# A change to a kernel

A Trainium2 kernel in raw Bass. Each change is traced through the code before it is run; then its result is given, and at the end why.

## The inputs

From the reference program:

~~~python
kernel_name = 'mk_recurrent_d2_jaxref_r8_1112e0'
~~~

The reference program's inputs, by name, type and shape:

~~~text
L0_attn_x: float32 [16, 256, 128]
L0_attn_W_qkv: float32 [384, 128]
L0_attn_W_out: float32 [128, 128]
L0_attn_b_out: float32 [128]
L0_ffn_gate_w: float32 [128, 8]
L0_ffn_w1: float32 [8, 128, 64]
L0_ffn_b1: float32 [8, 64]
L0_ffn_w2: float32 [8, 64, 128]
L0_ffn_b2: float32 [8, 128]
L1_attn_theta_K: float32 [128, 128]
L1_attn_theta_V: float32 [128, 128]
L1_attn_theta_Q: float32 [128, 128]
L1_attn_W0: float32 [128, 128]
L1_attn_b0: float32 [128]
L1_ffn_Wg: float32 [128, 8]
L1_ffn_W1: float32 [8, 128, 512]
L1_ffn_b1: float32 [8, 512]
L1_ffn_W2: float32 [8, 512, 128]
L1_ffn_b2: float32 [8, 128]
~~~

## The kernel

This version passes the check below. Parts that the changes do not touch are left out, as marked.

~~~python
from contextlib import ExitStack
import concourse.bass as bass
from concourse import mybir
F32 = mybir.dt.float32
BF16 = mybir.dt.bfloat16
I32 = mybir.dt.int32
U32 = mybir.dt.uint32
ALU = mybir.AluOpType
ACT = mybir.ActivationFunctionType
AX = mybir.AxisListType
P = 128
LN_EPS = 1e-5
ATT_EPS = 1e-6
NORM_EPS = 1e-9
LR = 0.01
RSQRT_SEED = 0x5F3759DF
EXP_FLOOR = -87.0
HUGE = float(1 << 60)
TILES = 4
LEVELS = 7
BASE = 16
FIRST = BASE.bit_length() - 1
BLOCKS = P // BASE
DIAG = BASE * (BASE + 1)
TILE_ROOM = BLOCKS * BASE * (P + 1)
NEWTON = 3
HALVES = 2
UNIT = HALVES * P
RING = 4
ROW = P + 2
COL_ID, COL_W = P, P + 1
CHOICES = 2
ENDS = ((0, 1), (1, 2), (2, 4), (4, 6), (6, 7), (7, 8))
YBUFS = 4
SLOT = P // TILES
PARTS = 3
XBUFS = 5
HALF = P // 2
GATES_LAG = 2
FIRST_IDLE = 12
IDLE = 2
WIDE = (0, 1, 6, 7)
FIRST_X = 2
ROOTS_TO = {0: 1, 1: 3, 3: 8}
ORDER = (
# ... lines 46 to 94 left out
def two_block_kernel(nc, x, W_qkv, W_out, b_out, gate_w, w1_0, b1_0, w2_0, b2_0,
                     theta_K, theta_V, theta_Q, W0, b0, Wg, W1, b1, W2, b2, out):
    seqs, seq_len, D = x.shape
    E = gate_w.shape[1]
    HID0 = E * w1_0.shape[2]
    F = W1.shape[2]
# ... lines 101 to 104 left out
    JF = F // P
    HT = E * JF
    tokens = n_tiles * P
    REGION = tokens + UNIT
    MIN_UNITS = 3
    FIRST_UNITS = 1
    FIRST_ALL = FIRST_UNITS * E
    FILLINGS = 2 + RING
    GROUP_SENDS = 16 * CHOICES * TILES
    GW = TILES * P
    RATE = 2.0 * LR / D
    x_rows = x.rearrange("s (h p) d -> p (s h) d", p=P)
    out_rows = out.rearrange("s (h p) d -> p (s h) d", p=P)
    routed = nc.dram_tensor("routed", (E * REGION, ROW), F32, kind="Internal").ap()
    results = nc.dram_tensor("results", (CHOICES * tokens + (FILLINGS + YBUFS) * UNIT, D), F32, kind="Internal").ap()
    n_room = nc.dram_tensor("n_room", (TILES, TILE_ROOM), F32, kind="Internal").ap()
    inv_room = nc.dram_tensor("inv_room", (2, TILES, TILE_ROOM), F32, kind="Internal").ap()
    def whole_rows(room):
        return room[..., 0:P * P]
    def diagonal_blocks(room):
        return (room.rearrange("t (b x) -> (t b) x", b=BLOCKS)[:, 0:BASE * P]
                .rearrange("n (r c) -> n r c", c=P)[:, :, 0:BASE])
    ctx = ExitStack()
    with ctx:
        def sb(name, shape, dt=F32):
            return ctx.enter_context(nc.sbuf_tensor(name, shape, dt))
        def banks(name):
            return ctx.enter_context(nc.psum_tensor(name, [P, 2, 512], F32))
        def sem(name):
            return ctx.enter_context(nc.semaphore(name))
        x_all = sb("x_all", [P, n_tiles, D])
        w1_all = sb("w1_all", [P, E, F])
        w2_all = sb("w2_all", [P, HT, D])
        w1_l0 = sb("w1_l0", [P, E, HID0 // E])
        w2_l0 = sb("w2_l0", [P, J0, D])
# ... lines 140 to 163 left out
        before = sb("before", [P, P], BF16)
# ... lines 165 to 188 left out
        GT = 2 * TILES
# ... lines 190 to 235 left out
        s1 = sb("s1", [P, n_tiles, D])
        ring = sb("ring", [P, RING, HALVES, ROW])
        xu = sb("xu", [P, HALVES, D])
        xuT = sb("xuT", [P, UNIT])
        h1T = sb("h1T", [P, JF, UNIT])
        yw = nat[:, 0:YBUFS * HALVES, :].rearrange("p (i a) d -> p i a d", i=YBUFS)
        yb = sb("yb", [P, HALVES, D])
        y_to = sb("y_to", [P, YBUFS, HALVES], U32)
        spare = sb("spare", [P, YBUFS, HALVES], I32)
        silu_first = sb("silu_first", [P, 1])
        y_wt = sb("y_wt", [P, HALVES])
        def mix1(first, end):
            return w1_all[:, first:end, :].rearrange("p g (t d) -> p (g t) d", d=D)
        res_lower = [w1_all[:, g, :].rearrange("p (a d) -> p a d", d=D) for g in range(groups - 1)] + [nT[0][:, :, :]]
        res_higher = [w2_all[:, g * TILES:(g + 1) * TILES, :] for g in range(groups)]
        psA, psB, psC, psD = (banks(n) for n in ("psA", "psB", "psC", "psD"))
        def rank_bank(g):
            return (psC[:, 1, GW - (TILES + 1) * E:GW] if g == groups - 1 else psA[:, 1, P:P + (TILES + 1) * E])
        def sum_ps_of(g):
            return (psD, psA, psB, psC)[(g - 1) // 2][:, (g - 1) % 2, :]
        def tiles(ps, n=TILES):
            return ps.rearrange("p (t d) -> p t d", d=P)[:, 0:n, :]
        def pairs(ps):
            return ps[:, :, :].rearrange("p b (t d) -> p b t d", t=2)
        def by_pair(m):
            return m.rearrange("p (b t) d -> p b t d", b=2)
        x_in = [sem(f"x_in{i}") for i in range(3)]
        w_nat = sem("w_nat")
        w_small = sem("w_small")
        w_gates = sem("w_gates")
        w_b2 = sem("w_b2")
        w_l0 = sem("w_l0")
        w_l1 = sem("w_l1")
        consts = sem("consts")
        ident_in = sem("ident_in")
        b2_zeroed = sem("b2_zeroed")
        b2_ready = sem("b2_ready")
        pool_order = sem("pool_order")
        prep_ps = sem("prep_ps")
        prep_sb = sem("prep_sb")
        prep_dve = sem("prep_dve")
        dve_order = sem("dve_order")
        apart = sem("apart")
        table_ready = sem("table_ready")
        fill_in = sem("fill_in")
        prefilled = sem("prefilled")
        inv_zeroed = sem("inv_zeroed")
        n_out = sem("n_out")
        n_base_in = sem("n_base_in")
        inv_out = sem("inv_out")
        inv_in = sem("inv_in")
        half_ps = sem("half_ps")
        reach_ready = sem("reach_ready")
        sum_sb = sem("sum_sb")
        lower_in = [sem(f"lower_in{g}") for g in range(groups)]
        res_in = [sem(f"res_in{g}") for g in range(groups)]
        S = {n: sem(n) for n in (
            "roots0_ready", "roots1_ready", "xn0_ready", "xt0_ps", "xt0_ready", "v0_ps", "v0_ready", "lg0_read", "k0_ps", "k0_ready", "q0_ps",
            "q0_ready", "d_ready", "th_ready", "tanh_ready", "sel0_ready", "selb_ready", "tok_ready", "weights_ready",
            "kv0_ps", "kv0_ready", "selT_ps", "selT_ready", "att_ps", "z0_ready", "s0_raw", "s0_ready",
            "hid0_ps", "hg0_ready", "y0_ps", "gg0_ready", "silu0_ready", "x1_ready", "xn1_ready",
            "xt1_ps", "xt1_ready", "res_ps", "res_ready", "lg1_read", "rank_ps", "rank_read", "slots_ready",
            "copy_sent", "rows_sent", "rows_landed",
            "kT_ps", "kT_ready", "qT_ps", "qT_ready", "n_ps", "n_ready", "qk_ps", "qk_ready",
            "cross_ps", "cross_ready", "base_ready",
            *(f"xinv{lv}_ready" for lv in range(FIRST, LEVELS - 1)),
            *(f"xinvT{lv}_ready" for lv in range(FIRST, LEVELS)),
            *(f"join{lv}_ps" for lv in range(FIRST, LEVELS)),
            *(f"p{lv}_ps" for lv in range(FIRST, LEVELS)),
            *(f"p{lv}_ready" for lv in range(FIRST, LEVELS)),
            "xt_ps",
            "u1_ps", "u1_ready", "res2_ps", "res2_ready", "u2_ps", "u2_ready", "o_ps",
            "s1_ready",
            "unit_in",
            "ring_free",
            "xu_ready", "xuT_ps", "xuT_ready",
            "hid_ps",
            "gelu_ready",
            "h1_free",
            "yb_ready",
            "yw_ready",
            *(f"y_sent{i}" for i in range(YBUFS)),
            "y_landed",
            "sum_ps", "mix_ready", "silu1_ready", "x2_ready", "x_out",
        )}
        SEEDED = {"y_landed": YBUFS, "unit_in": 1, "ring_free": RING, "h1_free": JF,
                  "gelu_ready": JF, "yw_ready": HALVES}
        def wait_on(eng, name, value):
            eng.wait_ge(S[name], value + SEEDED.get(name, 0))
        def blocks(m, lv, odd):
            return m.rearrange("p t (n a b) -> p t n a b", a=2, b=1 << lv)[:, :, :, odd, :]
        def halves(ps, lv, odd, g):
            if g in WIDE:
                return blocks(tiles(ps), lv, odd)
            return packed(ps, lv)
        def packed(ps, lv):
            return ps[:, 0:TILES * HALF].rearrange("p (t n b) -> p t n b", t=TILES, b=1 << lv)
        assert J0 == 4 and BASE == 16 and LEVELS == 7 and E == 8
        def gate_tiles(p):
            first = 0 if p < groups else TILES
            return slice(first, GT if p >= GATES_LAG else TILES)
        def first_pass(eng, work, unit_work):
            for entry in ORDER:
                g, step = entry.split(" ", 1)
                if g == "U":
                    what, *k = step.split()
                    unit_work(what, *map(int, k))
                else:
                    work(step, int(g))
        def resid_banks(g):
            return psD if g < FIRST_X else psC if g == groups - 1 else psB
        MAX_UNITS = (CHOICES * tokens) // UNIT + MIN_UNITS * E
        def unit_bounds(eng, first=0, last=E + 1):
            eng.wait_ge(table_ready, 1)
            return [eng.value_load(table[0:1, e:e + 1], min_val=FIRST_ALL, max_val=MAX_UNITS)
                    for e in range(first, last)]
        def other_units(eng, bounds, hid, out, between=lambda: None):
            for e in range(E):
                hid(bounds[e], e)
                out(bounds[e] - 1, e - 1 if e else E - 1, e)
                with eng.Fori(bounds[e] + 1, bounds[e + 1]) as u:
                    hid(u, e)
                    out(u - 1, e, e)
            between()
            out(bounds[E] - 1, E - 1, None)
        block = ctx.enter_context(nc.Block())
        @block.sync
        def _(sp):
# ... lines 364 to 386 left out
            for e in range(E):
                for n in range(MIN_UNITS):
                    at = e * REGION + n * UNIT
                    sp.dma_start(routed[at:at + UNIT, :].rearrange("(a p) d -> p a d", p=P),
                                 ring[:, n + 1 if n else e % 2, :, :]).then_inc(prefilled, 16)
            sp.sem_inc(S["unit_in"], SEEDED["unit_in"])
            def load_unit(u, row):
                wait_on(sp, "unit_in", u * 16)
                sp.sem_inc(apart, 1)
                wait_on(sp, "ring_free", u - RING + 1)
                sp.dma_start(ring[:, bass.ds(u % RING, 1), :, :].rearrange("p r a d -> p (r a) d"),
                             routed[bass.ds(row, UNIT), :].rearrange("(a p) d -> p a d", p=P)
                             ).then_inc(S["unit_in"], 16)
            def work(step, g):
                par = g % 2
                if step == "gram_n":
                    if g:
                        sp.wait_ge(n_base_in, 16 * g)
                        sp.sem_inc(apart, 1)
                    wait_on(sp, "n_ready", g + 1)
                    sp.dma_start(whole_rows(n_room).rearrange("t (p c) -> p t c", p=P), nT[par][:, :, :]
                                 ).then_inc(n_out, 16)
                elif step == "diag":
                    sp.wait_ge(n_out, 16 * (g + 1))
                    if g:
                        sp.sem_inc(apart, 1)
                        wait_on(sp, "base_ready", g)
                    sp.dma_start(n_base[:, 0:BASE * BASE].rearrange("n (r c) -> n r c", c=BASE),
                                 diagonal_blocks(n_room)).then_inc(n_base_in, 16)
                    if g == 1:
                        sp.dma_start(w1_all[:, :, :], W1.rearrange("e d f -> d e f")).then_inc(w_l1, 16)
                    elif g == 2:
                        sp.dma_start(w2_all[:, :, :], W2.rearrange("e f d -> (e f) d")
                                     .rearrange("(k p) d -> p k d", p=P)).then_inc(w_l1, 16)
                    elif g == 3:
                        sp.dma_start(b2_all[:, :, :].rearrange("p e d -> p (e d)"),
                                     b2.rearrange("(a e) d -> a (e d)", a=1).broadcast_to([P, E * D])).then_inc(w_l1, 16)
                elif step == "base":
                    if g == 0:
                        sp.wait_ge(inv_zeroed, 16)
                    else:
                        sp.wait_ge(inv_in, 16 * g)
                    sp.sem_inc(apart, 1)
                    wait_on(sp, "base_ready", g + 1)
                    for k in range(2):
                        sp.dma_start(diagonal_blocks(inv_room[k]),
                                     inv_base[:, k, 0:BASE * BASE].rearrange("n (r c) -> n r c", c=BASE)
                                     ).then_inc(inv_out, 16)
                elif step == "back":
                    sp.wait_ge(inv_out, 32 * (g + 1))
                    if g >= 2:
                        sp.sem_inc(apart, 1)
                        wait_on(sp, "u2_ps", g - 1)
                    sp.dma_start(inv[par].rearrange("p k t c -> p (k t) c"),
                                 whole_rows(inv_room).rearrange("k t (p c) -> p (k t) c", p=P)).then_inc(inv_in, 16)
# ... lines 442 to 459 left out
            for e in range(E):
                with sp.Fori(bounds[e], bounds[e + 1]) as u:
                    load_unit(u, nc.s_assert_within((u - bounds[e] + FIRST_UNITS) * UNIT + e * REGION,
                                                    e * REGION, e * REGION + tokens))
            wait_on(sp, "unit_in", bounds[E] * 16)
            sp.sem_inc(apart, 1)
            sp.sem_inc(S["unit_in"], 2 * 16)
            def load_results(c, g, to, signal):
                at = c * tokens + g * GW
                sp.dma_start(to[g], results[at:at + GW, :].rearrange("(p t) d -> p t d", t=TILES)
                             ).then_inc(signal[g], 16)
            def units_for(g, c):
                return sp.value_load(reach[0:1, 2 * g + c:2 * g + c + 1], min_val=FIRST_ALL, max_val=MAX_UNITS)
            sp.wait_ge(reach_ready, 1)
            for g in range(groups - 2):
                wait_on(sp, "y_landed", units_for(g, 0))
                sp.sem_inc(apart, 1)
                load_results(0, g, res_lower, lower_in)
            wait_on(sp, "y_landed", units_for(0, 1))
            sp.sem_inc(apart, 1)
            load_results(1, 0, res_higher, res_in)
            wait_on(sp, "y_landed", bounds[E - 1])
            sp.sem_inc(apart, 1)
            for g in range(groups - 2, groups):
                load_results(0, g, res_lower, lower_in)
            for g in range(1, groups - 1):
                wait_on(sp, "y_landed", units_for(g, 1))
                sp.sem_inc(apart, 1)
                load_results(1, g, res_higher, res_in)
            wait_on(sp, "y_landed", bounds[E])
            sp.sem_inc(apart, 1)
            load_results(1, groups - 1, res_higher, res_in)
# ... lines 492 to 497 left out
        def _(pool):
            done = [0]
            def ordered(ins):
                ins.then_inc(pool_order, 1)
                done[0] += 1
                pool.wait_ge(pool_order, done[0])
# ... lines 504 to 549 left out
            pool.affine_select(out=before[:, :], in_=before[:, :], compare_op=ALU.is_gt, fill=0.0,
                               base=0, pattern=[[1, P]], channel_multiplier=-1)
            pool.iota(spare[:, :, :], pattern=[[UNIT, YBUFS], [P, HALVES]], channel_multiplier=1,
                      base=CHOICES * tokens + FILLINGS * UNIT)
            for n in range(FILLINGS):
# ... lines 555 to 569 left out
            last.then_inc(consts, 1)
            pool.sem_inc(S["y_landed"], SEEDED["y_landed"])
            def work(step, g):
                par = g % 2
                def ready(*names):
                    for n in names:
                        wait_on(pool, n, g + 1)
                    pool.sem_inc(apart, 1)
                if step == "landed" and g:
                    pool.wait_ge(S["rows_sent"], g * GROUP_SENDS)
                    pool.sem_inc(S["rows_landed"], 1)
                elif step == "copies":
                    ready("xn1_ready")
                    pool.tensor_copy(send[par][:, 1, :, 0:D],
                                     send[par][:, 0, :, 0:D]).then_inc(S["copy_sent"], 1)
                elif step.startswith("send"):
                    t = int(step[4:])
                    if g == 0 and t == 0:
                        pool.wait_ge(prefilled, 16 * E * MIN_UNITS)
                        pool.sem_inc(apart, 1)
                    ready("copy_sent", "weights_ready", "slots_ready")
                    if t:
                        pool.wait_ge(S["rows_sent"], g * GROUP_SENDS + 16 * CHOICES * t)
                    for c in range(CHOICES):
                        pool.indirect_dma_start(
                            routed[:, :], bass.IndirectOffsetOnAxis(ap=slot[par][:, c, t:t + 1], axis=0),
                            send[par][:, c, t, :], None).then_inc(S["rows_sent"], 16)
            def send_results(u, buf):
                for a in range(HALVES):
                    wait_on(pool, "yw_ready", u * HALVES + a + 1)
                    pool.sem_inc(apart, 1)
                    pool.indirect_dma_start(
                        results[:, :], bass.IndirectOffsetOnAxis(ap=y_to[:, buf, a:a + 1], axis=0),
                        yw[:, buf, a, :], None).then_inc(S[f"y_sent{buf}"], 16)
                if not (isinstance(u, int) and u == 0):
                    pool.wait_ge(S[f"y_sent{(buf - 1) % YBUFS}"], (u - buf + (YBUFS if buf else 0)) * (16 * HALVES // YBUFS))
                    pool.sem_inc(S["y_landed"], 1)
            def unit_work(what, k=0):
                if what == "sent":
                    pool.wait_ge(S["rows_sent"], groups * GROUP_SENDS)
                    pool.sem_inc(S["rows_landed"], 1)
                elif what == "out":
                    send_results(k, k % YBUFS)
            first_pass(pool, work, unit_work)
            send_results(FIRST_ALL - 1, (FIRST_ALL - 1) % YBUFS)
            pool.wait_ge(table_ready, 1)
            rounds_end = pool.value_load(table[0:1, 2 * E + 1:2 * E + 2], min_val=FIRST_ALL,
                                         max_val=MAX_UNITS + YBUFS - 1)
            assert FIRST_ALL % YBUFS == 0
            with pool.Fori(FIRST_ALL, rounds_end, YBUFS) as u:
                for buf in range(YBUFS):
                    send_results(u + buf if buf else u, buf)
            pool.wait_ge(S[f"y_sent{YBUFS - 1}"], rounds_end * (16 * HALVES // YBUFS))
            pool.sem_inc(S["y_landed"], 1)
        def load_small(act):
            act.dma_start(b1_nat[0:HT, :], b1.rearrange("e (j p) -> (e j) p", p=P)).then_inc(w_nat, 16)
            act.dma_start(b1_nat[HT:HT + J0, :], b1_0.rearrange("e h -> (e h)")
                          .rearrange("(j p) -> j p", p=P)).then_inc(w_nat, 16)
            act.dma_start(wv_gate0[:, D:], gate_w).then_inc(w_gates, 16)
            act.dma_start(res_gate1[:, D:], Wg).then_inc(w_gates, 16)
        @block.tensor
        def _(pe):
            mm = nc.tensor.matmul
            tr = nc.tensor.transpose
            def idle_products(n, to=psC[:, 1, 0:P]):
                for _ in range(n):
                    mm(to, ident[:, :], ident[:, :], start=True, stop=True)
            pe.wait_ge(ident_in, 1)
            idle_products(FIRST_IDLE)
            pe.wait_ge(consts, 1)
            pe.wait_ge(w_nat, 16 * (8 + 2))
            for n, i in enumerate((NAT_Q, NAT_K, NAT_OUT, NAT_TK)):
                last = tr(psD[:, 0, n * P:(n + 1) * P], nat[:, i, :], ident[:, :])
            last.then_inc(prep_ps, 1)
            for n, i in enumerate((NAT_TQ, NAT_TV, NAT_W0)):
                tr(psD[:, 1, n * P:(n + 1) * P], nat[:, i, :], ident[:, :])
            tr(psD[:, 1, 3 * P:3 * P + HT + J0], b1_nat[:, :],
               ident[0:HT + J0, 0:HT + J0]).then_inc(prep_ps, 1)
            pe.sem_inc(S["h1_free"], SEEDED["h1_free"])
            def col(t):
                return slice(t * P, (t + 1) * P)
            def work(step, g):
                def ready(name, per=1, k=1):
                    wait_on(pe, name, g * per + k)
                ps_x = resid_banks(g)
                par, xT0, xT = g % 2, xnT0[g % 2], xnT1[g % XBUFS]
                if step == "idle":
                    idle_products(IDLE)
                elif step == "wv":
                    pe.wait_ge(prep_sb, 1)
                    mm(psB[:, 0, 0:P], nat[:, NAT_V, :], woutT, start=True, stop=True).then_inc(prep_ps, 1)
                elif step == "weights":
                    pe.wait_ge(prep_sb, 3)
                    mm(psC[:, 0, 0:P], nat[:, NAT_TQ, :], w0T, start=True, stop=True)
                    mm(psB[:, 1, 0:P], nat[:, NAT_TK, :], w0T, start=True, stop=True).then_inc(prep_ps, 1)
                elif step == "xt0":
                    ready("xn0_ready")
                    if g:
                        wait_on(pe, "s0_raw", g)
                    for t in range(TILES):
                        last = tr(psA[:, 0, col(t)], xn[:, t, :], ident[:, :])
                    last.then_inc(S["xt0_ps"], 1)
                elif step == "v":
                    if g == 0:
                        pe.wait_ge(w_gates, 16 * 2)
                        pe.wait_ge(prep_sb, 2)
                    ready("xt0_ready")
                    for t in range(TILES):
                        last = mm(pairs(psA)[:, t // 2, t % 2, 0:D + E], xT0[:, col(t)], wv_gate0[:, :],
                                  start=True, stop=True)
                    last.then_inc(S["v0_ps"], 1)
                elif step == "k":
                    ready("v0_ready")
# ... lines 683 to 779 left out
                elif step == "kT":
                    if g:
                        wait_on(pe, "cross_ready", g)
                    if g == groups - 1:
                        wait_on(pe, "res_ready", groups)
                        wait_on(pe, "lg1_read", groups)
                    mm(psC[:, 0, :], tkT, xT[:, :], start=True, stop=True).then_inc(S["kT_ps"], 1)
                elif step == "qT":
                    if g:
                        wait_on(pe, "qk_ready", g)
                    if g == groups - 1:
                        wait_on(pe, "rank_read", groups)
                    mm(psC[:, 1, :], tqT, xT[:, :], start=True, stop=True).then_inc(S["qT_ps"], 1)
                elif step == "gram_n":
                    ready("kT_ready")
                    for t in range(TILES):
                        last = mm(psC[:, 0, col(t)], kT[:, col(t)], kT[:, col(t)], start=True, stop=True)
                    last.then_inc(S["n_ps"], 1)
                elif step == "gram_q":
                    ready("kT_ready")
                    ready("qT_ready")
                    for t in range(TILES):
                        last = mm(psC[:, 1, col(t)], kT[:, col(t)], qT[:, col(t)], start=True, stop=True)
                    last.then_inc(S["qk_ps"], 1)
                elif step == "gram_x":
                    ready("n_ready")
                    for s in range(2):
                        a, b = col(2 * s), col(2 * s + 1)
                        mm(psC[:, 0, a], kT[:, a], kT[:, b], start=True, stop=True)
                        last = mm(psC[:, 0, b], kT[:, a], qT[:, b], start=True, stop=True)
                    last.then_inc(S["cross_ps"], 1)
                elif step == f"half{LEVELS - 1}":
# ... lines 812 to 878 left out
                    for s in range(2):
                        last = mm(psD[:, 0, col(s)], xinvT[par][:, 2 * s + 1, :], res2[:, s, :],
                                  start=True, stop=True)
                    last.then_inc(S["u2_ps"], 1)
                elif step == "out":
                    if g == 0:
                        pe.wait_ge(prep_sb, 4)
                    ready("qk_ready")
                    ready("u2_ready")
                    for t in range(TILES):
                        o = psD[:, 1, col(t)]
                        mm(o, xT[:, col(t)], m_out[:, :], start=True, stop=False)
                        if t % 2:
                            mm(o, crossT[par][:, t, :], upd[:, t - 1, :], start=False, stop=False)
                        last = mm(o, qkT[par][:, t, :], upd[:, t, :], start=False, stop=True)
                    last.then_inc(S["o_ps"], 1)
            def turn(u):
                pe.wait_ge(S["xu_ready"], u + 1)
                for a in range(HALVES):
                    last = tr(psB[:, 0, col(a)], xu[:, a, :], ident[:, :])
                last.then_inc(S["xuT_ps"], 1)
            def hid(u, e):
                pe.wait_ge(S["xuT_ready"], u + 1)
                for j in range(JF):
                    if j % 2 == 0:
                        wait_on(pe, "gelu_ready", (u - 1) * JF + j + 2)
                    last = mm(psA[:, j // 2, (j % 2) * UNIT:(j % 2 + 1) * UNIT],
                              w1_all[:, e, j * P:(j + 1) * P], xuT[:, :], start=True, stop=True)
                    if j % 2:
                        last.then_inc(S["hid_ps"], 1)
                turn(u + 1)
            def out(u, f, e):
                wait_on(pe, "yw_ready", u * HALVES)
                if e is None:
                    for a in range(HALVES):
                        for k in range(JF):
                            if a == 0:
                                wait_on(pe, "gelu_ready", u * JF + k + 1)
                            last = mm(psC[:, a, 0:D], h1T[:, k, a * P:(a + 1) * P],
                                      w2_all[:, f * JF + k, :], start=(k == 0), stop=(k == JF - 1))
                            if a == HALVES - 1:
                                last.then_inc(S["h1_free"], 1)
                        if a == 0:
                            last.then_inc(half_ps, 1)
                    return
                for k in range(JF):
                    wait_on(pe, "gelu_ready", u * JF + k + 1)
                    for a in range(HALVES):
                        last = mm(psC[:, a, 0:D], h1T[:, k, a * P:(a + 1) * P],
                                  w2_all[:, f * JF + k, :], start=(k == 0), stop=(k == JF - 1))
                    last.then_inc(S["h1_free"], 1)
            def first_out(u):
                wait_on(pe, "yw_ready", u * HALVES)
                for a in range(HALVES):
                    for k in range(JF):
                        if a == 0:
                            wait_on(pe, "gelu_ready", u * JF + k + 1)
                        last = mm(psB[:, 1, col(a)], h1T[:, k, a * P:(a + 1) * P],
                                  w2_all[:, u % E * JF + k, :], start=(k == 0), stop=(k == JF - 1))
                        if a == HALVES - 1:
                            last.then_inc(S["h1_free"], 1)
            def unit_work(what, k=0):
                if what == "first":
                    pe.wait_ge(w_l1, 16 * 3)
                    wait_on(pe, "s0_raw", groups)
                    wait_on(pe, "gg0_ready", groups)
                    wait_on(pe, "res_ready", groups - 1)
                    wait_on(pe, "lg1_read", groups - 1)
                    wait_on(pe, "rank_read", groups - 1)
                    turn(0)
                elif what == "hid":
                    load_bounds(BOUNDS_BY[k])
                    hid(k, k % E)
                elif what == "out":
                    first_out(k)
            bounds = []
            BOUNDS_BY = [min(max(2 * (k - 3), 0) + (k == FIRST_ALL - 1), E + 1) for k in range(FIRST_ALL)]
            def load_bounds(upto):
                if len(bounds) < upto:
                    bounds.extend(unit_bounds(pe, len(bounds), upto))
            first_pass(pe, work, unit_work)
            def lower(g):
                pe.wait_ge(lower_in[g], 16)
                if g == 1:
                    wait_on(pe, "s1_ready", groups)
                elif g == 5:
                    pe.wait_ge(S["xuT_ready"], bounds[E] + 1)
                elif g == 7:
                    wait_on(pe, "yw_ready", bounds[E] * HALVES)
                mm(sum_ps_of(g), ident[:, :], res_lower[g], start=True, stop=False)
            other_units(pe, bounds, hid, out, lambda: lower(1))
            for g in range(2, groups):
                lower(g)
# ... lines 972 to 975 left out
        def _(act):
            load_small(act)
            f = nc.scalar.activation
            act.sem_inc(S["gelu_ready"], SEEDED["gelu_ready"])
            def normalise(to, g, rstd, shift, first, signal):
                for t in range(TILES):
                    last = f(to[:, t, 0:D], x_all[:, g * TILES + t, :], ACT.Identity,
                             scale=rstd[:, first + t:first + t + 1], bias=shift[:, first + t:first + t + 1])
                last.then_inc(S[signal], 1)
            def work(step, g):
                par = g % 2
                def ready(name, per=1, k=1):
                    wait_on(act, name, g * per + k)
# ... lines 989 to 994 left out
                elif step == "weights":
                    f(wT[:, 4:7, :], tiles(psD[:, 1, :], 3), ACT.Copy)
                    f(b1T[:, :], psD[:, 1, 3 * P:3 * P + HT + J0], ACT.Copy).then_inc(prep_sb, 1)
                    act.wait_ge(prep_ps, 4)
                    f(m_out[:, :], psC[:, 0, 0:P], ACT.Copy).then_inc(prep_sb, 1)
                elif step == "cb0":
                    act.wait_ge(w_small, 16 * 2)
# ... lines 1002 to 1057 left out
                elif step == "kT":
                    ready("kT_ps")
                    f(kT[:, :], psC[:, 0, :], ACT.Copy).then_inc(S["kT_ready"], 1)
                elif step == "qT":
                    ready("qT_ps")
                    f(qT[:, :], psC[:, 1, :], ACT.Copy).then_inc(S["qT_ready"], 1)
                elif step == "gram_x":
                    ready("cross_ps")
                    f(crossT[par][:, 0::2, :], tiles(psC[:, 0, :])[:, 0::2, :], ACT.Copy,
                      scale=-RATE, bias=-RATE)
                    f(crossT[par][:, 1::2, :], tiles(psC[:, 0, :])[:, 1::2, :], ACT.Copy,
                      bias=1.0).then_inc(S["cross_ready"], 1)
                elif step == f"half{LEVELS - 1}":
# ... lines 1071 to 1097 left out
            def turned(u):
                act.wait_ge(S["xuT_ps"], u + 1)
                f(xuT[:, :], psB[:, 0, 0:UNIT], ACT.Copy).then_inc(S["xuT_ready"], 1)
            def gelus(u, e):
                for j in range(JF):
                    n = e * JF + j
                    if j % 2 == 0:
                        act.wait_ge(S["hid_ps"], u * (JF // 2) + j // 2 + 1)
                    wait_on(act, "h1_free", (u - 1) * JF + j + 1)
                    f(h1T[:, j, :], psA[:, j // 2, (j % 2) * UNIT:(j % 2 + 1) * UNIT], ACT.Gelu,
                      bias=b1T[:, n:n + 1]).then_inc(S["gelu_ready"], 1)
            def out(u, f, e):
                if e is not None:
                    gelus(u + 1, e)
            def unit_work(what, k=0):
                if what == "first":
                    turned(0)
                elif what == "hid":
                    turned(k + 1)
                elif what == "gelu":
                    gelus(0, 0)
                elif what == "out":
                    gelus(k + 1, (k + 1) % E)
                    if k > FIRST_ALL // 2 - 1:
                        bounds.extend(unit_bounds(act, len(bounds), len(bounds) + (E + 1) // 3))
            bounds = []
            first_pass(act, work, unit_work)
            other_units(act, bounds, lambda u, e: turned(u + 1), out)
            f(silu_first[:, :], b1T[:, 0:1], ACT.Silu)
            act.wait_ge(sum_sb, 1)
# ... lines 1128 to 1132 left out
        def _(dve):
            v = nc.vector
            counted = [0]
            def link(ins):
                ins.then_inc(dve_order, 1)
                counted[0] += 1
                dve.wait_ge(dve_order, counted[0])
            def wait_apart(value, *signals):
                for s in signals:
                    dve.wait_ge(S[s], value)
                dve.sem_inc(apart, 1)
            def weight_products():
                dve.wait_ge(prep_ps, 4)
                dve.wait_ge(prep_sb, 3)
                dve.sem_inc(apart, 1)
                v.tensor_tensor(res_gate1[:, 0:D], tvT, psB[:, 1, 0:P], ALU.subtract).then_inc(prep_dve, 1)
                dve.wait_ge(prep_dve, 1)
                v.tensor_scalar(res_gate1[:, 0:D], res_gate1[:, 0:D], RATE, None, ALU.mult).then_inc(prep_dve, 1)
                dve.sem_inc(S["ring_free"], SEEDED["ring_free"])
                dve.sem_inc(S["yw_ready"], SEEDED["yw_ready"])
                v.tensor_copy(filled[:, :], region0[:, :]).then_inc(prep_dve, 1)
                dve.wait_ge(prep_dve, 3)
            def split_b2():
# ... lines 1156 to 1164 left out
                link(v.tensor_copy(b2_part[2][:, :], b2_rest[:, :]))
                link(v.tensor_scalar(b2_sum[:, :], b2_part[0][:, :], part_of[:, 0:1], None, ALU.mult))
                for k in (1, 2):
                    link(v.tensor_scalar(b2_rest[:, :], b2_part[k][:, :], part_of[:, k:k + 1], None, ALU.mult))
                    link(v.tensor_tensor(b2_sum[:, :], b2_sum[:, :], b2_rest[:, :], ALU.add))
                for t in range(TILES):
# ... lines 1171 to 1173 left out
            def moments(stats, mv, first, n, x_first):
                for t in range(n):
                    last = v.bn_stats(stats[:, first + t, :], x_all[:, x_first + t:x_first + t + 1, :])
                link(last)
                for t in range(n):
                    last = v.bn_aggr(mv[:, first + t, :], stats[:, first + t, :])
                link(last)
            def inverse_roots(rstd, shift, mv, first, n, signal):
                ts = slice(first, first + n)
                r, a, ve, sd = rstd[:, ts], nt_a[:, 0:n], var_e[:, 0:n], seed[:, 0:n]
                link(v.tensor_scalar(ve, mv[:, ts, 1], LN_EPS, None, ALU.add))
                link(v.tensor_scalar(sd, ve.bitcast(I32), 1, None, ALU.logical_shift_right))
                link(v.tensor_scalar(r.bitcast(I32), sd, -1.0, float(RSQRT_SEED), ALU.mult, ALU.add))
                for _ in range(NEWTON):
                    link(v.scalar_tensor_tensor(a, r, -0.5, r, ALU.mult, ALU.mult))
                    link(v.tensor_tensor(a, a, ve, ALU.mult))
                    link(v.scalar_tensor_tensor(r, a, 1.5, r, ALU.add, ALU.mult))
                v.scalar_tensor_tensor(shift[:, ts], mv[:, ts, 0], -1.0, r, ALU.mult,
                                       ALU.mult).then_inc(S[signal], 1)
            def shifted(lg, ts, signal):
                m = max_lg[:, ts]
                link(v.tensor_reduce(m, lg, AX.X, ALU.max))
                v.tensor_tensor(by_pair(d_lg[:, ts, :]), lg,
                                by_pair(m.unsqueeze(2)).broadcast_to([P, 2, 2, E]),
                                ALU.subtract).then_inc(S[signal], 1)
            def within(m, size, row, col, rows, cols):
                at = row * BASE + col
                return (m.rearrange("n (i x) -> n i x", x=size * (BASE + 1))[:, :, at:at + rows * BASE]
                        .rearrange("n i (r c) -> n i r c", c=BASE)[:, :, :, 0:cols])
# ... lines 1203 to 1229 left out
            def work(step, g):
                par = g % 2
                group = slice(g * TILES, (g + 1) * TILES)
                def ready(name, per=1, k=1):
                    wait_on(dve, name, g * per + k)
                def four(m):
                    return m.unsqueeze(1).broadcast_to([P, TILES, P])
                def odd_mask(lv):
                    return blocks(four(mask_lv[:, lv - FIRST, :].bitcast(I32)), lv, 1)
                def gates_of(m):
                    return m[:, gate_tiles(g)]
                def each(m, n=E):
                    return m.unsqueeze(2).broadcast_to([P, m.shape[1], n])
                def twice(m):
                    return m.unsqueeze(1).broadcast_to([P, CHOICES, *m.shape[1:]])
                if step == "stats":
                    if g in (1, 3):
# ... lines 1247 to 1259 left out
                elif step == "floor":
# ... lines 1261 to 1264 left out
                    d = gates_of(d_lg)
                    v.tensor_scalar(d, d, EXP_FLOOR, None, ALU.max).then_inc(S["d_ready"], 1)
                elif step == "sel":
                    ready("d_ready")
# ... lines 1269 to 1324 left out
                elif step == "att":
                    ready("att_ps")
                    link(v.tensor_scalar(z0[:, :].rearrange("p (b t) -> p b t", b=2), pairs(psA)[:, :, :, D],
                                         ATT_EPS, None, ALU.add))
                    v.reciprocal(z0[:, :], z0[:, :]).then_inc(S["z0_ready"], 1)
                elif step == "bias0":
# ... lines 1331 to 1381 left out
                elif step == "gram_n":
                    if g == 0:
                        dve.wait_ge(consts, 3)
                    ready("n_ps")
                    v.scalar_tensor_tensor(nT[par][:, :, :], tiles(psC[:, 0, :]), 1.0, four(mask_n[:, :]),
                                           ALU.add, ALU.mult).then_inc(S["n_ready"], 1)
                elif step == "base":
# ... lines 1389 to 1393 left out
                elif step == "gram_q":
                    ready("qk_ps")
                    v.scalar_tensor_tensor(qkT[par][:, :, :], tiles(psC[:, 1, :]), 1.0, four(mask_q[:, :]),
                                           ALU.add, ALU.mult).then_inc(S["qk_ready"], 1)
                elif step.startswith("join") and int(step[4:]) < LEVELS - 1:
# ... lines 1399 to 1416 left out
            def make_table():
                link(v.tensor_tensor(cnt_f[:, :], filled[0:1, :], region0[0:1, :], ALU.subtract))
                link(v.tensor_scalar(cnt_i[:, :], cnt_f[:, :], float(UNIT - 1), None, ALU.add))
                link(v.tensor_scalar(units_i[:, :], cnt_i[:, :], UNIT.bit_length() - 1, None,
                                     ALU.logical_shift_right))
                link(v.tensor_scalar(cnt_f[:, :], units_i[:, :], float(MIN_UNITS), -float(FIRST_UNITS), ALU.max,
                                     ALU.add))
                link(v.memset(bound_f[:, 0:1], float(FIRST_ALL)))
                for e in range(E):
                    link(v.tensor_tensor(bound_f[:, e + 1:e + 2], bound_f[:, e:e + 1],
                                         cnt_f[:, e:e + 1], ALU.add))
                link(v.tensor_scalar(units_i[:, 0:1], bound_f[:, E:E + 1], float(YBUFS - 1), None, ALU.add))
                v.tensor_scalar(table[:, 2 * E + 1:2 * E + 2], units_i[:, 0:1], YBUFS.bit_length() - 1,
                                YBUFS.bit_length() - 1, ALU.logical_shift_right, ALU.logical_shift_left)
                v.tensor_copy(table[:, E + 1:2 * E + 1], filled[0:1, :])
                v.tensor_copy(table[:, 0:E + 1], bound_f[:, :]).then_inc(table_ready, 1)
                def per_group(m):
                    return m.unsqueeze(1).broadcast_to([1, groups - 1, 2])
                link(v.tensor_tensor(reach_f[:, :, :], held[:, :, :], per_group(region0[0:1, E - 2:E]), ALU.subtract))
                link(v.tensor_scalar(held_i[:, :, :], reach_f[:, :, :], float(UNIT - 1), None, ALU.add))
                link(v.tensor_scalar(held_i[:, :, :], held_i[:, :, :], UNIT.bit_length() - 1, None,
                                     ALU.logical_shift_right))
                link(v.tensor_scalar(reach_f[:, :, :], held_i[:, :, :], float(FIRST_UNITS), -float(FIRST_UNITS),
                                     ALU.max, ALU.add))
                v.tensor_tensor(reach[:, :].rearrange("a (p e) -> a p e", e=2), reach_f[:, :, :],
                                per_group(bound_f[:, E - 2:E]), ALU.add).then_inc(reach_ready, 1)
            def take(u):
                wait_on(dve, "unit_in", u * 16 + 16)
                v.tensor_scalar(xu[:, :, :],
                                ring[:, bass.ds(u % RING, 1), :, 0:D].rearrange("p r a d -> p (r a) d"),
                                1.0, None, ALU.mult).then_inc(S["xu_ready"], 1)
            def take_ahead(u):
                dve.wait_ge(S["xuT_ps"], u + 2)
                take(u + 2)
            def results_of(u, f, ps, by_halves=False):
                wait_on(dve, "yw_ready", u * HALVES)
                wait_on(dve, "y_landed", u - YBUFS + 1)
                at = ring[:, bass.ds(u % RING, 1), :, :]
                mine = bass.ds(u % YBUFS, 1)
                v.tensor_scalar(y_to[:, mine, :].rearrange("p r a -> p (r a)").unsqueeze(2),
                                at[:, :, :, COL_ID:COL_ID + 1].bitcast(I32)
                                .rearrange("p r a d -> p (r a) d"), 0.0, None, ALU.add)
                v.tensor_scalar(y_wt[:, :].unsqueeze(2), at[:, :, :, COL_W:COL_W + 1]
                                .rearrange("p r a d -> p (r a) d"), 1.0, None,
                                ALU.mult).then_inc(S["ring_free"], 1)
                wait_on(dve, "ring_free", u + 1)
                for a in range(HALVES):
                    last = v.tensor_scalar(yb[:, a, :], b2_all[:, f, :], y_wt[:, a:a + 1], None, ALU.mult)
                last.then_inc(S["yb_ready"], 1)
                wait_on(dve, "yb_ready", u + 1)
                for a in range(HALVES):
                    if a == 0 and by_halves:
                        dve.wait_ge(half_ps, 1)
                    else:
                        wait_on(dve, "h1_free", (u + 1) * JF)
                    v.scalar_tensor_tensor(yw[:, mine, a, :], ps[:, a:a + 1, :], y_wt[:, a:a + 1], yb[:, a:a + 1, :],
                                           ALU.mult, ALU.add).then_inc(S["yw_ready"], 1)
            def unit_work(what, k=0):
                if what == "first":
                    take(0)
                    dve.wait_ge(S["xuT_ps"], 1)
                    take(1)
                elif what == "hid":
                    take_ahead(k)
                elif what == "out":
                    results_of(k, k % E, tiles(psB[:, 1, :], HALVES))
                    if k > FIRST_ALL // 2 - 1:
                        bounds.extend(unit_bounds(dve, len(bounds), len(bounds) + (E + 1) // 3))
            bounds = []
            first_pass(dve, work, unit_work)
            other_units(dve, bounds, lambda u, e: take_ahead(u),
                        lambda u, f, e: results_of(u, f, psC[:, :, 0:D], e is None))
            def spare_places():
                wait_on(dve, "yw_ready", bounds[E] * HALVES)
                for n in range(YBUFS - 1):
                    wait_on(dve, "y_landed", bounds[E] + n - YBUFS + 1)
                    mine = bass.ds((bounds[E] + n) % YBUFS, 1)
                    v.tensor_scalar(y_to[:, mine, :].rearrange("p r a -> p (r a)").unsqueeze(2),
                                    spare[:, mine, :].rearrange("p r a -> p (r a)").unsqueeze(2), 0.0, None,
                                    ALU.add).then_inc(S["yw_ready"], HALVES)
            dve.wait_ge(lower_in[0], 16)
            dve.wait_ge(res_in[0], 16)
            v.tensor_tensor(mix1(0, 1), mix1(0, 1), res_higher[0], ALU.add).then_inc(sum_sb, 1)
            def finish(first, end):
                ts = slice(first * TILES, end * TILES)
                m = mix1(first, end)
                dve.wait_ge(S["silu1_ready"], end)
                v.tensor_tensor(m, s1[:, ts, :], m, ALU.mult).then_inc(S["mix_ready"], end - first)
                dve.wait_ge(S["mix_ready"], end)
                v.tensor_tensor(x_all[:, ts, :], x_all[:, ts, :], m, ALU.add).then_inc(S["x2_ready"], end - first)
            dve.wait_ge(S["s1_ready"], groups)
            for first, end in ENDS:
                finish(first, end)
                if first == 0:
                    spare_places()
_INS = ['L0_attn_x', 'L0_attn_W_qkv', 'L0_attn_W_out', 'L0_attn_b_out', 'L0_ffn_gate_w', 'L0_ffn_w1',
        'L0_ffn_b1', 'L0_ffn_w2', 'L0_ffn_b2', 'L1_attn_theta_K', 'L1_attn_theta_V',
        'L1_attn_theta_Q', 'L1_attn_W0', 'L1_attn_b0', 'L1_ffn_Wg', 'L1_ffn_W1', 'L1_ffn_b1',
        'L1_ffn_W2', 'L1_ffn_b2']
_OUTS = [((16, 256, 128), 'float32')]
def kernel(**inputs):
    import numpy as _np
    import concourse.bacc as _bacc
    from concourse import mybir as _mybir
    from concourse.bass_utils import run_bass_kernel_spmd as _run
    nc = _bacc.Bacc("TRN2", target_bir_lowering=False, num_devices=1)
    arrays, args = {}, []
    for name in _INS:
        a = _np.ascontiguousarray(inputs[name])
        arrays[f"in_{name}_dram"] = a
        args.append(nc.dram_tensor(f"in_{name}_dram", a.shape, _mybir.dt.from_np(a.dtype), kind="ExternalInput").ap())
    for i, (shape, dtype) in enumerate(_OUTS):
        dt = _mybir.dt.from_np(_np.dtype(dtype))
        args.append(nc.dram_tensor(f"out_{i}_dram", shape, dt, kind="ExternalOutput").ap())
    two_block_kernel(nc, *args)
    r = _run(nc, [arrays], core_ids=[0])
    got = tuple(r.results[0][f"out_{i}_dram"] for i in range(len(_OUTS)))
    return got[0]
~~~

## The check

Each version is built for the chip and then run in the instruction-level simulator with its race detector on. The run must end, and the outputs must be finite and agree with the reference within bounds. A version can fail by a data race, a semaphore race, a deadlock, NaN or inf, wrong values, a read of memory that it has not written, or a refusal by the build. The simulator fills memory that was never written with NaN and refuses most reads of bytes that still belong to an earlier tile.

## Change 1, to the kernel above

~~~diff
--- before.py
+++ after.py
@@ -284,7 +284,6 @@
         n_base_in = sem("n_base_in")
         inv_out = sem("inv_out")
         inv_in = sem("inv_in")
-        half_ps = sem("half_ps")
         reach_ready = sem("reach_ready")
         sum_sb = sem("sum_sb")
         lower_in = [sem(f"lower_in{g}") for g in range(groups)]
@@ -316,9 +315,10 @@
             "yw_ready",
             *(f"y_sent{i}" for i in range(YBUFS)),
             "y_landed",
+            "half_ps",
             "sum_ps", "mix_ready", "silu1_ready", "x2_ready", "x_out",
         )}
-        SEEDED = {"y_landed": YBUFS, "unit_in": 1, "ring_free": RING, "h1_free": JF,
+        SEEDED = {"half_ps": FIRST_ALL - 1, "y_landed": YBUFS, "unit_in": 1, "ring_free": RING, "h1_free": JF,
                   "gelu_ready": JF, "yw_ready": HALVES}
         def wait_on(eng, name, value):
             eng.wait_ge(S[name], value + SEEDED.get(name, 0))
@@ -646,6 +646,7 @@
             tr(psD[:, 1, 3 * P:3 * P + HT + J0], b1_nat[:, :],
                ident[0:HT + J0, 0:HT + J0]).then_inc(prep_ps, 1)
             pe.sem_inc(S["h1_free"], SEEDED["h1_free"])
+            pe.sem_inc(S["half_ps"], SEEDED["half_ps"])
             def col(t):
                 return slice(t * P, (t + 1) * P)
             def work(step, g):
@@ -909,24 +910,16 @@
                 turn(u + 1)
             def out(u, f, e):
                 wait_on(pe, "yw_ready", u * HALVES)
-                if e is None:
-                    for a in range(HALVES):
-                        for k in range(JF):
-                            if a == 0:
-                                wait_on(pe, "gelu_ready", u * JF + k + 1)
-                            last = mm(psC[:, a, 0:D], h1T[:, k, a * P:(a + 1) * P],
-                                      w2_all[:, f * JF + k, :], start=(k == 0), stop=(k == JF - 1))
-                            if a == HALVES - 1:
-                                last.then_inc(S["h1_free"], 1)
+                for a in range(HALVES):
+                    for k in range(JF):
                         if a == 0:
-                            last.then_inc(half_ps, 1)
-                    return
-                for k in range(JF):
-                    wait_on(pe, "gelu_ready", u * JF + k + 1)
-                    for a in range(HALVES):
+                            wait_on(pe, "gelu_ready", u * JF + k + 1)
                         last = mm(psC[:, a, 0:D], h1T[:, k, a * P:(a + 1) * P],
                                   w2_all[:, f * JF + k, :], start=(k == 0), stop=(k == JF - 1))
-                    last.then_inc(S["h1_free"], 1)
+                        if a == HALVES - 1:
+                            last.then_inc(S["h1_free"], 1)
+                    if a == 0:
+                        last.then_inc(S["half_ps"], 1)
             def first_out(u):
                 wait_on(pe, "yw_ready", u * HALVES)
                 for a in range(HALVES):
@@ -1466,7 +1459,7 @@
                 wait_on(dve, "yb_ready", u + 1)
                 for a in range(HALVES):
                     if a == 0 and by_halves:
-                        dve.wait_ge(half_ps, 1)
+                        wait_on(dve, "half_ps", u + 2 - FIRST_ALL)
                     else:
                         wait_on(dve, "h1_free", (u + 1) * JF)
                     v.scalar_tensor_tensor(yw[:, mine, a, :], ps[:, a:a + 1, :], y_wt[:, a:a + 1], yb[:, a:a + 1, :],
@@ -1485,7 +1478,7 @@
             bounds = []
             first_pass(dve, work, unit_work)
             other_units(dve, bounds, lambda u, e: take_ahead(u),
-                        lambda u, f, e: results_of(u, f, psC[:, :, 0:D], e is None))
+                        lambda u, f, e: results_of(u, f, psC[:, :, 0:D], True))
             def spare_places():
                 wait_on(dve, "yw_ready", bounds[E] * HALVES)
                 for n in range(YBUFS - 1):
~~~

### Trace

1. The diff, hunk by hunk.
 - `half_ps = sem("half_ps")` is removed as a free semaphore.
 - `"half_ps"` enters the dictionary `S`, and `SEEDED` gives it `FIRST_ALL - 1`.
 - The tensor engine adds `pe.sem_inc(S["half_ps"], SEEDED["half_ps"])` beside the seed of `h1_free`.
 - `out(u, f, e)` loses its separate branch for `e is None`. Every unit now runs half 0 over all `k`, then half 1 over all `k`, into `psC[:, a, 0:D]`. `half_ps` rises after half 0, `h1_free` during half 1.
 - In `results_of` the half-0 wait becomes `wait_on(dve, "half_ps", u + 2 - FIRST_ALL)`.
 - `other_units` on the vector engine passes `True` for `by_halves` on every unit.

2. Names and legality. `FIRST_ALL = FIRST_UNITS * E` is set before `SEEDED` is built, and E is asserted to be 8, so the seed is 7. All printed users of `half_ps` are converted to `S["half_ps"]` or `wait_on`. The left-out lines cannot be searched for the old name. The semaphore count is unchanged: one removed, one added. No tensor is added.

3. Which unit is the first to use the new path? `first_pass` on the vector engine extends `bounds` in `out` when `k > 3`, by `(E + 1) // 3` = 3 each time. `other_units` needs nine entries, which means k = 4, 5, 6. So `first_out` covers units 0 to 6, and Pool agrees: after its first pass it calls `send_results(FIRST_ALL - 1, ...)`, unit 7. `ORDER` itself is left out, but `bound_f[:, 0:1]` is set to `float(FIRST_ALL)`, so `bounds[0]` = 8 and the first call is `out(bounds[0] - 1, E - 1, 0)`, unit 7.

4. The count by hand.
 - Unit 7: the seed is 7, and half 0 adds 1, making 8. The vector engine waits for (7 + 2 - 8) + 7 = 8.
 - Unit 8: the semaphore reaches 9; the wait is (8 + 2 - 8) + 7 = 9.
 - Unit 20: fourteen calls from unit 7 through 20 give 7 + 14 = 21; the wait is 14 + 7 = 21.
 - Last unit, `bounds[E] - 1`: the semaphore reaches `bounds[E]`, and the wait value is u + 1 = `bounds[E]`.

 `first_out` does not raise `half_ps`, and `unit_work` calls `results_of` with the default `by_halves=False`, so those seven units neither add nor wait. The seed stands for exactly them. The counts match.

5. Can a later increment satisfy an earlier wait, or two increments compete for one? The raise for unit u+1 sits in `out(u + 1)`, whose first line waits `yw_ready` at `(u + 1) * HALVES` above the seed. That requires both vector writes of unit u, and the half-0 write follows the `half_ps` wait on the same queue. So at the wait the semaphore cannot be beyond u + 1. The seed comes from the same engine's program, before the first pass, and 8 cannot be reached without the matmul's own increment. The increment is attached to the last half-0 matmul, `k == JF - 1`, which the Trainium skill treats as a real completion signal: engine-attached updates fire on instruction completion, and matmuls finish in program order. All JF contributions to half 0 have then landed.

6. PSUM: the vector engine now reads half 0 while half 1 is being written, for every unit that goes through `out`. `psC` is `[P, 2, 512]` in F32, 2048 bytes per second index, so `psC[:, 0, 0:D]` and `psC[:, 1, 0:D]` are different banks. The Trainium skill's PSUM page makes a collision a matter of the same bank and quadrant; different banks run clean. `start=True` on half 1 clears bits only in its own bank. The half-1 read still waits `h1_free` at `(u + 1) * JF`, reached only after the last half-1 matmul. Between `out(u)` and `out(u + 1)` the tensor engine issues `hid`, into `psA`, and `turn`, into `psB[:, 0]`, neither in `psC`. The overwrite of bank 0 by unit u+1 is held by the `yw_ready` wait of step 5.

7. Does the moved `h1_free` free `h1T` too early? Previously column block k was freed after both halves' matmuls at k. Now the increment for k comes in the half-1 pass, after the whole half-0 pass and after half 1's own read of block k. `gelus(u + 1)` waits `(u * JF) + j + 1` before overwriting `h1T[:, j, :]`. With JF increments per unit in k order, block j has been read by both halves. The per-unit total is still JF, so the absolute values in `gelus` and `results_of` are unaffected.

8. Does delaying the frees create a cycle? `out(u)` now needs all JF gelus of unit u before it frees any block. Gelus of unit u need `h1_free` from `out(u - 1)` and `hid_ps` from `hid(u)`, both issued earlier. Moreover `hid(u + 1)` precedes `out(u)` and already waits `gelu_ready` at `u * JF + j + 2` for even j, which reaches all of unit u. So the gelu waits in `out(u)` are already satisfied. Gelus of unit u+1 simply start later. No cycle; the cost could only be time.

9. Does an earlier half-0 write of `yw` expose another consumer? Its buffer is guarded by `wait_on(dve, "y_landed", u - YBUFS + 1)`, before either half. Pool waits `u * HALVES + a + 1` for each half and reads only `yw[:, buf, a, :]` plus `y_to`, written before the half. `y_wt` and `yb` are fenced by the `ring_free` and `yb_ready` waits just above. Raising `yw_ready` by one early cannot let the tensor engine start the next unit, since it asks for both.

10. First use and tail. Unit 7 enters `psC` with bank 0 first, as before, while its bank 1 is touched later than before, so any release that covered the old interleaving covers this one too. In the tail, `lower(7)` writes `psC` bank 0 only after `yw_ready` at `bounds[E] * HALVES`, which includes the last unit's two reads. `lower(1)` in `between` uses `psD`. The last unit's matmul order and wait are the old ones under a new count.

11. Weighing. The riskiest new access is the half-0 read of `psC` during half-1 matmuls in the steady loop. It is closed by the bank split, by the increment on the last half-0 matmul, and by `wait_on(pe, "yw_ready", u * HALVES)` for the next overwrite. The seeded count resolves to u + 1 on the first, middle and last trips. No fault is found in the printed lines; the forecast is that the version passes.

Verdict before the run: it passes the check (chance of passing: 95 in 100).

### Result

The version passed the check. It also gave the right result on a Trainium2 chip.

## Why change 1 passed

A near version failed with a data race:

~~~text
PsumBankConflict: PSUM bank conflict (core 0): DVE READ(psC) and the earlier PE WRITE(psC) both use PSUM bank 4, partitions 0-31, and nothing orders them: the earlier instruction is PE instruction #1259 and engine DVE is only synchronized with PE instructions through #1255.
Prior Instruction I-3567 :  PE Matmult wait:S[gelu_ready]>=R[PE_tmp_3541] out=[dt.float32@psC_set:[[1024, 128], [1, 128]]] in=[dt.float32@w2_all_set+3968:[[4096, 128], [1, 128]], dt.float32@h1T_set+768:[[1024, 128], [1, 128]]] start_tensor_calc=False stop_tensor_calc=True tile_size=(128, 128) tile_position=(0, 0)  update:S[half_ps]++1
[cut]
~~~

From that version to this one:

~~~diff
--- before.py
+++ after.py
@@ -319,5 +319,5 @@
             "sum_ps", "mix_ready", "silu1_ready", "x2_ready", "x_out",
         )}
-        SEEDED = {"half_ps": FIRST_ALL, "y_landed": YBUFS, "unit_in": 1, "ring_free": RING, "h1_free": JF,
+        SEEDED = {"half_ps": FIRST_ALL - 1, "y_landed": YBUFS, "unit_in": 1, "ring_free": RING, "h1_free": JF,
                   "gelu_ready": JF, "yw_ready": HALVES}
         def wait_on(eng, name, value):
@@ -1460,5 +1460,5 @@
                 for a in range(HALVES):
                     if a == 0 and by_halves:
-                        wait_on(dve, "half_ps", u + 1 - FIRST_ALL)
+                        wait_on(dve, "half_ps", u + 2 - FIRST_ALL)
                     else:
                         wait_on(dve, "h1_free", (u + 1) * JF)
~~~

The easiest break is unit 7, the first to use `out`, whose vector-engine wait must not open before half 0 is finished. Both versions wait for the absolute value u + 1: 8 + (u + 1 - 8) in the near version, 7 + (u + 2 - 8) in this one. At unit 7 that is 8. A seed of `FIRST_ALL` is already 8, so the wait holds nothing. A seed of `FIRST_ALL - 1` is 7, and only the last half-0 matmul's `then_inc(S["half_ps"], 1)` makes it 8.

The near run shows that prevented pair: the PE matmul updating `half_ps` and a DVE read of `psC`, both in bank 4, unordered. The offset +3968 is row 31 of `w2_all`, so f = 7 and k = 3, which fits the first `out(bounds[0] - 1, E - 1, 0)`. The unit is likely 7, though the message does not name it. The surplus of one would persist in later units.

The rule comes from the code's counts and the message. The Trainium skill adds that two engines in one bank and quadrant collide, while half 1's other bank is safe.

The trace in hindsight. The forecast was right. Step 4 decided it: 7 + 1 = 8 at unit 7, 21 at unit 20 and `bounds[E]` at the end all recount, and the near run fails with one more in the seed. Steps 5 and 6 close early raises and the overlap of the two banks.

Step 8 is false in one case: "`hid(u + 1)` precedes `out(u)`" does not hold for the last unit, since the final `out(bounds[E] - 1, E - 1, None)` has no later `hid`. Its gelu waits are met by that unit's own gelus, so no cycle follows.

Step 3 inferred seven first-pass outputs because `ORDER` is left out; Pool's `send_results(FIRST_ALL - 1, ...)` supports it. Step 2's doubt about the old name is settled: the version built and ran.

To carry over. When a one-shot semaphore becomes a seeded running count, add seed and wait offset into one absolute value and check that, at the first unit using it, the seed alone falls one increment short.
